# A change to a kernel

A Trainium2 kernel in Tile for eight cores. Each change is traced through the code before it is run; then its result is given, and at the end why.

## The inputs

From the reference program:

~~~python
kernel_name = 'mk_xattn_seq_d1_seqx_r4_890192'
~~~

The reference program's inputs, by name, type and shape, before any split over the cores:

~~~text
x: bfloat16 [4, 1024, 256]
ctx_768: bfloat16 [4, 64, 192]
L0_xattn_Wq1: bfloat16 [256, 1024]
L0_xattn_Wk1: bfloat16 [256, 1024]
L0_xattn_Wv1: bfloat16 [256, 1024]
L0_xattn_Wo1: bfloat16 [1024, 256]
L0_xattn_bo1: bfloat16 [256]
L0_xattn_Wq2: bfloat16 [256, 1024]
L0_xattn_Wk2: bfloat16 [192, 1024]
L0_xattn_Wv2: bfloat16 [192, 1024]
L0_xattn_Wo2: bfloat16 [1024, 256]
L0_xattn_bo2: bfloat16 [256]
L0_xattn_Wp: bfloat16 [256, 2048]
L0_xattn_bp: bfloat16 [2048]
L0_xattn_W2: bfloat16 [1024, 256]
L0_xattn_b2: bfloat16 [256]
L0_xattn_g1: bfloat16 [256]
L0_xattn_be1: bfloat16 [256]
L0_xattn_g2: bfloat16 [256]
L0_xattn_be2: bfloat16 [256]
L0_xattn_g3: bfloat16 [256]
L0_xattn_be3: bfloat16 [256]
~~~

## The kernel

This version passes the check below. Parts that the changes do not touch are left out, as marked.

~~~python
from contextlib import contextmanager
import concourse.bass as bass
import concourse.tile as tile
from concourse import mybir
from concourse.libnrt import PhysicalAddress, get_dma_mask_from_physical
from concourse.masks import make_identity
from concourse.kernels.custom_comms.operand import DstId, remote_transfer
BF = mybir.dt.bfloat16
F32 = mybir.dt.float32
ALU = mybir.AluOpType
ACTF = mybir.ActivationFunctionType
POOL = mybir.EngineType.Pool
PRE = "L0_xattn_"
D = 256
HEADS = 16
HP = HEADS // 2
CTXD = 192
NKEY2 = 64
FF = 1024
TOK = 512
EPS = 1e-5
SCALE = 0.125
PIECES = [[0], [1], [2, 3], [4, 5, 6, 7]]
CHUNKS = [(0, 2), (2, 1), (3, 1)]
FILL_BUDGETS = [0.8, 1.25, 1.25]
STEP_US = 1.15
WARM = 12
SAFE_LO, SAFE_HI = 1e-15, 1e15
GROUP = [list(range(8))]
def input_shard_spec():
    return {
        "x": (("core_a", "core_b"), "hbm", None),
        "ctx_768": (("core_a", "core_b"), None, None),
        PRE + "Wq2": (None, "hbm"),
        PRE + "Wk2": (None, "hbm"),
        PRE + "Wv2": (None, "hbm"),
        PRE + "Wo2": ("hbm", None),
    }
class Op:
    def __init__(self, eng, cost, deps, fn, alloc, free, wait, kind):
        self.eng, self.cost, self.deps, self.fn = eng, cost, deps, fn
        self.alloc, self.free, self.wait, self.kind = alloc, free, wait, kind
        self.end = None
class Chain:
    def __init__(self, name, rank):
        self.name, self.rank, self.ops, self.pos = name, rank, [], 0
        self.psum, self.tiles, self.feed_forward = {}, {}, None
    def add(self, eng, cost, deps, fn, alloc=None, free=None, wait=0.0, kind=None):
        op = Op(eng, cost, deps, fn, alloc, free, wait, kind)
        self.ops.append(op)
        return op
    def groups(self):
        while True:
            if self.pos == len(self.ops):
                if self.feed_forward is None:
                    return
                self.feed_forward(False)
            cost = 0.0
            while self.pos < len(self.ops):
                op = self.ops[self.pos]
                if cost and op.wait >= 0 and (op.eng == "PE" or op.wait):
                    break
                if op.kind == "gelu":
# ... lines 64 to 69 left out
                cost += op.cost if op.eng == "PE" else 1e-3
            w = self.ops[self.pos].wait if self.pos < len(self.ops) else 0.0 if self.feed_forward is None else 1.9
            yield cost, w / 1.6
def flat(t):
    v = t[:]
    names = "abc"[:len(t.shape) - 1]
    return v.rearrange("p " + " ".join(names) + " -> p (" + " ".join(names) + ")")
class Kernel:
    def __init__(self, tc, ins, outs):
        self.tc = tc
        self.nc = tc.nc
        self.w = {k[len(PRE):]: v for k, v in ins.items() if k.startswith(PRE)}
        self.x = ins["x"]
        self.ctx = ins["ctx_768"]
        self.out = outs[0]
    def load(self, eng, name, shape, src):
        t = self.cp.tile(shape, BF, name=name)
        eng.dma_start(out=t[:], in_=src)
        return t
    def loads(self):
        nc, w, cp = self.nc, self.w, self.cp
        sp, act = nc.sync, nc.scalar
        self.xt = cp.tile([128, 4, D], BF, name="xt")
        xs = self.x.rearrange("o (t p) d -> p (o t) d", p=128)
        sp.dma_start(out=self.xt[:, 0:2], in_=xs[:, 0:2])
# ... lines 95 to 98 left out
        self.Wk = cp.tile([128, 2, 1024], BF, name="Wk")
        self.Wq = cp.tile([128, 2, 1024], BF, name="Wq")
        self.Wv = cp.tile([128, 2, 1024], BF, name="Wv")
        self.lnp = {}
        def col(eng, nm, n):
            t = cp.tile([128, n], BF, name="c_" + nm)
            eng.dma_start(out=t[:], in_=w[nm].rearrange("(k p) -> p k", p=128))
            if nm[0] == "g" or nm[:2] == "be":
                f = cp.tile([128, n], F32, name="f_" + nm)
                (nc.scalar.copy if nm[-1] == "1" else nc.gpsimd.tensor_copy)(f[:], t[:])
                t = f
            self.lnp[nm] = t
        def row(eng, nm):
            t = cp.tile([128, D], BF, name="r_" + nm)
            eng.dma_start(out=t[:], in_=w[nm][:].partition_broadcast(128))
            self.lnp[nm] = t
        sp.dma_start(out=self.Wk[:, :, 0:256], in_=wk[:, :, 0:256])
# ... lines 116 to 118 left out
        sp.dma_start(out=self.Wv[:, :, 0:256], in_=wv[:, :, 0:256])
        sp.dma_start(out=self.Wk[:, :, 256:1024], in_=wk[:, :, 256:1024])
        sp.dma_start(out=self.Wv[:, :, 256:1024], in_=wv[:, :, 256:1024])
        sp.dma_start(out=self.Wq[:, :, 256:1024], in_=wq[:, :, 256:1024])
        row(sp, "bo1")
        self.col, self.row = col, row
    def gated(self, name, shape, gate):
        t = self.cp.tile(shape, BF, name=name)
        v = t[0:1, 0, 0:1] if len(shape) == 3 else t[0:1, 0:1]
        self.nc.gpsimd.tensor_copy(v, gate)
        return t
    def loads_1(self, gate):
        nc, w = self.nc, self.w
        sp = nc.sync
        self.ctxt = self.gated("ctxt", [64, CTXD], gate)
        sp.dma_start(out=self.ctxt[:], in_=self.ctx.rearrange("o k d -> (o k) d"))
        self.Wk2 = self.gated("Wk2", [128, 2, 512], gate)
        self.Wv2 = self.gated("Wv2", [128, 2, 512], gate)
        for t, s in ((self.Wk2, w["Wk2"]), (self.Wv2, w["Wv2"])):
            nc.gpsimd.memset(t[64:128, 1, :], 0.0)
            sp.dma_start(out=t[:, 0, :], in_=s[0:128, :])
            sp.dma_start(out=t[0:64, 1, :], in_=s[128:192, :])
        self.Wq2 = self.gated("Wq2", [128, 2, 512], gate)
        sp.dma_start(out=self.Wq2[:], in_=w["Wq2"].rearrange("(k p) n -> p k n", p=128))
        nc.gpsimd.tensor_copy(self.Wo2[0][0:1, 0, 0:1], gate)
        sp.dma_start(out=self.Wo2[0][:], in_=w["Wo2"].rearrange("(k p) n -> p k n", p=128))
    def loads_2(self, gate):
        nc, w = self.nc, self.w
        sp = nc.sync
        def big(nm, k, n):
            t = self.gated(nm, [128, k, n], gate)
            sp.dma_start(out=t[:], in_=w[nm].rearrange("(k p) n -> p k n", p=128))
            return t
        self.Wo1 = big("Wo1", 8, D)
        self.row(sp, "bo2")
        self.col(sp, "g2", 2)
        self.col(sp, "be2", 2)
        self.col(sp, "g3", 2)
        self.col(sp, "be3", 2)
        self.col(sp, "bp", 16)
        self.row(sp, "b2")
        self.Wp = big("Wp", 2, 2048)
        self.W2 = big("W2", 8, D)
    def ps(self, shape, dt=F32):
        tag = self.slot
        if tag is None and self.wide and dt == F32:
            self.wide_n += 1
            tag = (None, "S", "O0", None, "S", "O1")[self.wide_n % 6]
        if tag == "S":
            return self.pS.tile(shape, dt, name="S", tag="S", bufs=2)
        if tag in ("O0", "O1"):
            return self.po.tile(shape, dt, name=tag, tag=tag, bufs=1)
        self.gn += 1
        return self.pg.tile(shape, dt, name="g", tag="g", bufs=2)
    def evac(self, dst, src):
        self.ev_n += 1
        if self.early and self.ev_n % 2:
            self.nc.scalar.copy(dst, src)
        else:
            self.nc.vector.tensor_copy(dst, src)
    def ln_stats(self, src):
        nc, wp = self.nc, self.wp
        n = len(src)
        st = wp.tile([128, 2, 6], F32, name="st", bufs=4)
        mv = wp.tile([128, 2, 2], F32, name="mv", bufs=4)
        ve = wp.tile([128, 2], F32, name="ve", bufs=4)
        rs = wp.tile([128, 2], F32, name="rs", bufs=4)
# ... lines 186 to 189 left out
        nc.vector.tensor_scalar(ve[:, 0:n], mv[:, 0:n, 1], EPS, None, ALU.add)
        nc.gpsimd.tensor_tensor(rs[:, 0:n], ve[:, 0:n], self.mhalf[:, 0:n], op=ALU.pow)
        return src, mv, rs
    def ln_norm(self, lst):
        src, mv, rs = lst
        xns = []
        for i, x in enumerate(src):
            xn = self.wp.tile([128, D], BF, name="xn", bufs=4)
            self.nc.vector.tensor_scalar(xn[:], x, mv[:, i, 0:1], rs[:, i:i + 1], ALU.subtract, ALU.mult)
            xns.append(xn)
        return xns
# ... lines 201 to 216 left out
    def q_proj(self, pi):
        nc = self.nc
        for hp in PIECES[pi]:
            c = slice(hp * 128, (hp + 1) * 128)
            p = self.ps([128, TOK])
            for kt in range(2):
                nc.tensor.matmul(p[:], self.Wq[:, kt, c], self.hT[:, kt, :], start=(kt == 0), stop=(kt == 1))
            self.evac(self.QT[:, hp, :], p[:])
            yield 0.53, 0
# ... lines 226 to 256 left out
    def send_piece(self, pi):
        self.send_pair(self.cc.sems[pi], (self.K[pi], self.V[pi]), 2)
# ... lines 259 to 276 left out
    def qk(self, st):
# ... lines 278 to 282 left out
        W = nit * 128
        per = 512 // W
        q0 = c0 * 128
        S = st["S"] = self.pS.tile([128, 2, 512], F32, name="S", tag="S", bufs=2)
# ... lines 287 to 294 left out
    def exp(self, st):
        P = st["P"] = self.wp.tile([128, 2, 512], BF, name="P", bufs=4)
        self.nc.scalar.activation(P[:], st["S"][:], ACTF.Exp, scale=SCALE)
    def av(self, st):
        t, k, nit = st["t"], st["k"], st["nit"]
        nc = self.nc
        P = st["P"]
        W = nit * 128
        per = 512 // W
        if st["u"] == 0:
            self.O = [self.po.tile([128, 4, 65], F32, name=f"O{q}", tag=f"O{q}", bufs=1) for q in range(2)]
        O = self.O
# ... lines 307 to 320 left out
    def unit_out(self, un):
        nc, wp = self.nc, self.wp
        Os = wp.tile([128, 4, 65], F32, name="Os", bufs=3)
        nc.vector.tensor_copy(Os[:], self.O[0][:])
        nc.vector.tensor_tensor(Os[:], Os[:], self.O[1][:], op=ALU.add)
        rl = self.rl[:, un * 4:(un + 1) * 4]
        nc.vector.reciprocal(rl, Os[:, :, 64])
        on = wp.tile([128, 4, 64], BF, name="on", bufs=4)
        eng = nc.vector if un == 15 else nc.gpsimd
        eng.tensor_tensor(on[:], Os[:, :, 0:64], rl.unsqueeze(2).to_broadcast([128, 4, 64]), op=ALU.mult)
        return on
    def oT_chain(self, st, on, oT):
        nc = self.nc
        pt = self.ps([128, 2, 128], BF)
        for i in range(2):
            nc.tensor.transpose(pt[:, i, :], on[:, 2 * i:2 * i + 2, :].rearrange("p h e -> p (h e)"), self.ident[:])
        hp = st["hp"]
        if st["nit"] == 2:
            nc.vector.tensor_copy(oT[:, hp, :], pt[:].rearrange("p i t -> p (i t)"))
        else:
            nc.vector.tensor_copy(oT[:, hp - 1:hp + 1, 0:128], pt[:])
        yield 0.14, 0
    def cross_chain(self):
        nc, cp = self.nc, self.cp
# ... lines 345 to 363 left out
        Wq2T = cp.tile([128, 4, D], BF, name="Wq2T")
# ... lines 365 to 379 left out
        for kt in range(2):
            p = self.ps([128, 4, 128])
            for hp in range(4):
                nc.tensor.matmul(p[:, hp, :], Wq2T[:, hp, kt * 128:(kt + 1) * 128], self.K2b[:, hp, :],
                                 start=True, stop=True)
            nc.vector.tensor_copy(self.A[0][:, kt, :], p[:].rearrange("p j k -> p (j k)"))
            if kt:
                self.send_pair(self.cc.sems[len(PIECES) + 9], (self.A, self.V2, self.Wo2), 3)
            yield 0.27, 0
    def c_ops(self, ti, oT, oi, after=(), safe=False):
        nc, wp = self.nc, self.wp
        oc = slice(oi * 128, (oi + 1) * 128)
        ch = Chain(f"c{ti}", ti)
        add, P = ch.add, ch.psum
        def tile(nm, shape, dt=BF, tag=None):
            tag = f"{tag or nm}_{ti}"
            if tag not in ch.tiles or ch.tiles[tag][0] != nm:
                ch.tiles[tag] = nm, wp.tile(shape, dt, name=tag, tag=tag, bufs=1)
            return ch.tiles[tag][1]
        def norm(x, extra, dep):
            src = {}
            def stats():
                src["l"] = self.ln_stats([x()])
            def scale():
                src["x"] = self.ln_norm(src["l"])
                nc.gpsimd.tensor_tensor(x(), x(), self.lnp[extra][:], op=ALU.add)
            s0 = add("DVE", 0.8, [dep], stats)
            s1 = add("POOL", 0.6, [s0], lambda: None)
            s2 = add("DVE", 0.33, [s1], scale, wait=3.0)
            return src, s2
        def turn(src, gname, bname, hT, dep, lb):
            def mm():
                P["t"] = self.ps([128, 2, 128], BF)
                for kt in range(2):
                    nc.tensor.transpose(P["t"][:, kt, :], src["x"][0][:, kt * 128:(kt + 1) * 128], self.ident[:])
            def ev(kt, act):
                gc, bc = self.lnp[gname][:, kt:kt + 1], self.lnp[bname][:, kt:kt + 1]
                if act and self.wide:
                    nc.scalar.activation(hT()[:, kt, :], P["t"][:, kt, :], ACTF.Identity, bias=bc, scale=gc)
                else:
                    nc.vector.tensor_scalar(hT()[:, kt, :], P["t"][:, kt, :], gc, bc, ALU.mult, ALU.add)
            t = add("PE", 0.15, [dep], mm, alloc=lb, wait=0.9)
            return [add("DVE", 0.26, [t], lambda: ev(0, 0), free=lb),
                    add("ACT", 0.35, [t], lambda: ev(1, 1), free=lb)]
        def x2():
            return tile("x2", [128, D], F32)[:]
        def x3():
            return tile("x3", [128, D], F32)[:]
        def wo1(lo, hi):
            if lo == 0:
                P["a"] = self.ps([128, D])
            for hp in range(lo, hi):
                nc.tensor.matmul(P["a"][:], oT[:, hp, oc], self.Wo1[:, hp, :], start=(hp == 0), stop=(hp == 7))
        a0 = add("PE", 0.8, [], lambda: wo1(0, 6), alloc="a1")
        a1 = add("PE", 0.27, [a0, *after], lambda: wo1(6, 8), wait=-1)
        a2 = add("DVE", 0.35, [a1], lambda: nc.vector.tensor_tensor(x2(), P["a"][:], self.xb[:, ti, :], op=ALU.add),
                 free="a1")
        src, dep = norm(x2, "bo2", a2)
        def h2T():
            return tile("h2T", [128, 2, 128], tag="hT")
        hs = turn(src, "g2", "be2", h2T, dep, "t2")
        def P2():
            return tile("P2", [128, 8, 128], tag="PG")
        def s2(t):
            P[t] = p = self.ps([128, 4, 128])
            for l in range(4):
                for kt in range(2):
                    nc.tensor.matmul(p[:, l, :], self.A[t][:, kt, l * 128:(l + 1) * 128], h2T()[:, kt, :],
                                     start=(kt == 0), stop=(kt == 1))
        def ex(t):
            nc.scalar.activation(P2()[:, t * 4:(t + 1) * 4, :], P[t][:], ACTF.Exp, scale=SCALE)
        if safe:
            e = [add("PE", 1, hs, lambda: self.cross_safe(h2T(), P2()))] * 2
        else:
            e = []
            for t in range(2):
                m = add("PE", 0.53, hs, lambda t=t: s2(t), alloc=t, wait=0 if t else 1.9)
                e.append(add("ACT", 0.48, [m], lambda t=t: ex(t), free=t, kind="exp"))
        def o2():
            return tile("o2", [128, 8, 2, 64])
        def av2(h0, n):
            P[h0 + 8] = p = self.ps([128, 2 * n, 65])
            for j in range(n):
                nc.tensor.matmul(p[:, 2 * j:2 * j + 2, :], P2()[:, h0 + j, :], self.V2[(h0 + j) // 4][:, (h0 + j) % 4],
                                 start=True, stop=True)
        def nrm(h0, n):
            p = P[h0 + 8]
            o = 64 + ti * 16 + 2 * h0
            rl = self.rl[:, o:o + 2 * n]
            nc.vector.reciprocal(rl, p[:, :, 64])
            nc.vector.tensor_tensor(o2()[:, h0:h0 + n].rearrange("p k h e -> p (k h) e"), p[:, :, 0:64],
                                    rl.unsqueeze(2).to_broadcast([128, 2 * n, 64]), op=ALU.mult)
            if h0 == 6 and not safe:
                self.cross_done += 1
                if self.cross_done == 4:
                    self.send_flag()
        os = []
        for h0, n in ((0, 3), (3, 3), (6, 2)):
            m = add("PE", 0.2, e[:1] if h0 == 0 else e, lambda h0=h0, n=n: av2(h0, n), alloc=h0 + 8,
                    wait=0 if h0 else 1.9)
            os.append(add("DVE", 0.62, [m], lambda h0=h0, n=n: nrm(h0, n), free=h0 + 8))
        def o2T():
            return tile("o2T", [128, 8, 128])
        def to2():
            P["o"] = pt = self.ps([128, 8, 128], BF)
            for hp in range(8):
                nc.tensor.transpose(pt[:, hp, :], o2()[:, hp].rearrange("p h e -> p (h e)"), self.ident[:])
        def eo2(g):
            s = slice(g * 4, (g + 1) * 4)
            (nc.scalar.copy if g and self.wide else nc.vector.tensor_copy)(o2T()[:, s], P["o"][:, s])
        m = add("PE", 0.53, os, to2, alloc="o", wait=1.3)
        eo = [add("DVE", 0.35, [m], lambda: eo2(0), free="o"), add("ACT", 0.48, [m], lambda: eo2(1), free="o")]
        def wo2():
            P["a"] = self.ps([128, D])
            for hp in range(8):
                nc.tensor.matmul(P["a"][:], o2T()[:, hp, :], self.Wo2[hp // 4][:, hp % 4, :], start=(hp == 0), stop=(hp == 7))
        m = add("PE", 1.07, eo, wo2, alloc="a2", wait=2.4)
        dep = add("DVE", 0.35, [m], lambda: nc.vector.tensor_tensor(x3(), P["a"][:], x2(), op=ALU.add), free="a2")
        src, dep = norm(x3, "b2", dep)
        def h3T():
            return tile("h3T", [128, 2, 128], tag="hT")
        hs = turn(src, "g3", "be3", h3T, dep, "t3")
        bp = self.lnp["bp"]
        def u():
            return tile("u", [128, 8, 128])
        def gl():
            return tile("gl", [128, 8, 128], tag="PG")
        def ff(f):
            P[f + 20] = p = self.ps([128, 4, 128])
            for l in range(4):
                for kt in range(2):
                    nc.tensor.matmul(p[:, l, :], self.Wp[:, kt, (f + l) * 128:(f + l + 1) * 128], h3T()[:, kt, :],
                                     start=(kt == 0), stop=(kt == 1))
        def gate(t):
            for l in range(4):
                m = t * 4 + l
                nc.scalar.activation(gl()[:, m, :], P[m - l + 28][:, l, :], ACTF.Gelu, bias=bp[:, m + 8:m + 9])
        def glu(t):
            for l in range(4):
                m = t * 4 + l
                nc.vector.scalar_tensor_tensor(u()[:, m, :], P[m - l + 20][:, l, :], bp[:, m:m + 1], gl()[:, m, :],
                                               op0=ALU.add, op1=ALU.mult)
        def bias(dst, t, f):
            nc.vector.tensor_tensor(dst()[:, t * 4:(t + 1) * 4, :], P[f + 20][:],
                                    bp[:, f:f + 4].unsqueeze(2).to_broadcast([128, 4, 128]), op=ALU.add)
        def w2(t):
            if t == 0:
                P["a"] = self.ps([128, D])
            for kt in range(t * 4, t * 4 + 4):
                nc.tensor.matmul(P["a"][:], u()[:, kt, :], self.W2[:, kt, :], start=(kt == 0), stop=(kt == 7))
        def yo():
            y = tile("y", [128, D])
            nc.vector.tensor_tensor(y[:], P["a"][:], x3(), op=ALU.add)
            (self.gather_safe if safe else self.gather)(ti, y)
        def feed_forward(direct):
            ch.feed_forward = None
            us = []
            if direct:
                gs = []
                for t in range(2):
                    m = add("PE", 0.53, hs, lambda t=t: ff(8 + t * 4), alloc=28 + 4 * t)
                    gs.append(add("ACT", 1.0, [m], lambda t=t: gate(t), free=28 + 4 * t, kind="gelu"))
                for t in range(2):
                    m = add("PE", 0.53, hs, lambda t=t: ff(t * 4), alloc=20 + 4 * t)
                    us.append(add("DVE", 1.06, [m, gs[t]], lambda t=t: glu(t), free=20 + 4 * t))
            else:
                ms = []
                for dst, f0 in ((gl, 8), (u, 0)):
                    for t in range(2):
                        f = f0 + t * 4
                        m = add("PE", 0.53, hs, lambda f=f: ff(f), alloc=f + 20, wait=0 if ms else 1.9)
                        ms.append(add("DVE", 0.62, [m], lambda dst=dst, t=t, f=f: bias(dst, t, f), free=f + 20))
                g = add("ACT", 0.95, ms, lambda: nc.scalar.activation(gl()[:], gl()[:], ACTF.Gelu), kind="gelu")
                us = [add("DVE", 0.62, [g], lambda: nc.vector.tensor_tensor(u()[:], gl()[:], u()[:], op=ALU.mult))] * 2
            m0 = add("PE", 0.53, us[:1], lambda: w2(0), alloc="a3")
            m1 = add("PE", 0.53, [m0, us[1]], lambda: w2(1), wait=-1)
            add("DVE", 0.35, [m1], yo, free="a3")
        ch.feed_forward = feed_forward
        return ch
    def gather(self, ti, y):
        nc, cc = self.nc, self.cc
        g = self.gath[ti]
        sem = cc.sems[len(PIECES) + ti]
        inc = cc.remote_dma_broadcast_einops(g[:], y[:], remote_sem=sem, repeat="R p f -> S p R f")
        cc.wait_inc(sem, inc, acquire=[g[:]])
        ov = self.out.rearrange("b n d -> (b n) d").rearrange("(r t p) d -> p r t d", r=8, p=128)
        nc.sync.dma_start(out=ov[:, :, ti, :], in_=g[:])
    def send_flag(self):
        nc, wp, cc = self.nc, self.wp, self.cc
        t = wp.tile([128, 128], F32, name="ok0", bufs=1)
        ok = wp.tile([128, 128], F32, name="ok1", bufs=1)
        fl = wp.tile([128, 2], BF, name="okf", bufs=1)
        nc.vector.tensor_scalar(t[:], self.rl[:], SAFE_LO, None, ALU.is_ge)
        nc.vector.scalar_tensor_tensor(ok[:], self.rl[:], SAFE_HI, t[:], op0=ALU.is_le, op1=ALU.mult)
        low = wp.tile([128, 1], F32, name="okm", bufs=1)
        nc.vector.tensor_reduce(low[:], ok[:], axis=mybir.AxisListType.X, op=ALU.min)
        nc.vector.tensor_scalar(fl[:], low[:].to_broadcast([128, 2]), -1.0, 1.0, ALU.mult, ALU.add)
        sem = cc.sems[len(PIECES) + 4]
        inc = cc.remote_dma_broadcast_einops(self.flags[:], fl[:], remote_sem=sem, repeat="R p f -> S p R f")
        cc.wait_inc(sem, inc, acquire=[self.flags[:]])
    def unsafe(self):
        nc, cp = self.nc, self.cp
        m = cp.tile([1, 1], F32, name="flm")
        i = cp.tile([1, 1], mybir.dt.int32, name="fli")
        nc.gpsimd.tensor_reduce(m[:], self.flags[:].rearrange("p r f -> p (r f)"),
                                axis=mybir.AxisListType.XYZWC, op=ALU.max)
        nc.gpsimd.tensor_copy(i[:], m[:])
        return nc.values_load(i[0:1, 0:1], min_val=0, max_val=1)
    def cross_safe(self, h2T, P2):
        nc, wp = self.nc, self.wp
        S = self.pS.tile([128, 2, 512], F32, name="S", tag="S", bufs=2)
# ... lines 591 to 595 left out
        mx = wp.tile([128, 16], F32, name="mx2", bufs=1)
        nc.vector.tensor_reduce(mx[:], Sv, axis=mybir.AxisListType.X, op=ALU.max)
        Sm = wp.tile([128, 16, 64], F32, name="Sm", bufs=1)
        nc.vector.tensor_tensor(Sm[:], Sv, mx[:].unsqueeze(2).to_broadcast([128, 16, 64]), op=ALU.subtract)
        Pt = wp.tile([128, 1024], BF, name="Pt", bufs=2)
        nc.scalar.activation(Pt[:], Sm[:].rearrange("p h k -> p (h k)"), ACTF.Exp, scale=SCALE)
        pt = self.ps([128, 8, 128], BF)
        for hp in range(8):
            nc.tensor.transpose(pt[:, hp, :], Pt[:, hp * 128:(hp + 1) * 128], self.ident[:])
        nc.vector.tensor_copy(P2[:], pt[:])
    def gather_safe(self, ti, y):
        nc, cc = self.nc, self.cc
        g, sem = self.gsafe[ti], cc.sems[len(PIECES) + 5 + ti]
        inc = cc.remote_dma_broadcast_einops(g[:], y[:], remote_sem=sem, repeat="R p f -> S p R f")
        cc.wait_inc(sem, inc, acquire=[g[:]])
        ov = self.out.rearrange("b n d -> (b n) d").rearrange("(r t p) d -> p r t d", r=8, p=128)
        nc.sync.dma_start(out=ov[:, :, ti, :], in_=g[:])
    def redo(self):
        nc, wp = self.nc, self.wp
        self.wide = False
        for ti in range(4):
            oT = wp.tile([128, 8, 128], BF, name="oTs", bufs=1)
            for hp in range(8):
                pi = next(i for i, p in enumerate(PIECES) if hp in p)
                k = PIECES[pi].index(hp)
                on = wp.tile([128, 2, 64], BF, name="ons", bufs=2)
                for h in range(2):
                    r = slice(h * 64, (h + 1) * 64)
                    S = self.pS.tile([128, 2, 512], F32, name="S", tag="S", bufs=2)
# ... lines 625 to 628 left out
                    mx = wp.tile([128, 1], F32, name="mx", bufs=2)
                    nc.vector.tensor_reduce(mx[:], Sv, axis=mybir.AxisListType.X, op=ALU.max)
                    nc.vector.tensor_scalar(mx[:], mx[:], -SCALE, None, ALU.mult)
                    Pt = wp.tile([128, 1024], BF, name="Pt", bufs=2)
# ... lines 633 to 636 left out
                    PT = wp.tile([128, 8, 128], BF, name="PTs", bufs=2)
                    nc.vector.tensor_copy(PT[:], pt[:])
                    O = self.po.tile([128, 65], F32, name="O0", tag="O0", bufs=1)
# ... lines 640 to 643 left out
                    l = wp.tile([128, 1], F32, name="ls", bufs=2)
                    nc.vector.reciprocal(l[:], O[:, 64:65])
                    nc.vector.tensor_scalar(on[:, h, :], O[:, 0:64], l[:, 0:1], None, ALU.mult)
                pt = self.ps([128, 128], BF)
                nc.tensor.transpose(pt[:], on[:].rearrange("p h e -> p (h e)"), self.ident[:])
                nc.vector.tensor_copy(oT[:, hp, :], pt[:])
            ch = self.c_ops(ti, oT, 0, safe=True)
            ch.feed_forward(True)
            for op in ch.ops:
                op.fn()
    def fill(self, budget):
        spent = 0.0
        self.credit = min(self.credit + budget, 1.5 * budget)
        self.gn = 0
        while self.credit > 0 and (self.wide or self.gn < 2):
            for ch in self.chains:
                if ch[1] <= self.now:
                    break
            else:
                break
            try:
                cost, delay = next(ch[0])
                delay *= 1.6
                spent += cost
                self.credit -= cost
                ch[1] = self.now + delay
            except StopIteration:
                if ch in self.chains:
                    self.chains.remove(ch)
        return spent
    def finish(self, chains):
        free = {"PE": 0.0, "DVE": 0.0, "ACT": 0.0, "POOL": 0.0}
        banks = {"g": [0.0, 0.0], "S": [0.0, 0.0], "O0": [0.0], "O1": [0.0]}
        held, frees, table = {}, {}, "exp"
        for ch in chains:
            if ch.feed_forward:
                ch.feed_forward(True)
            for op in ch.ops:
                if op.free is not None and op.end is None:
                    frees.setdefault((ch.name, op.free), []).append(op)
        left = [(r, ch, [o for o in ch.ops if o.end is None]) for r, ch in enumerate(chains)]
        exps = [o for _, _, ops in left for o in ops if o.kind == "exp"]
        while any(ops for _, _, ops in left):
            best = None
            for r, ch, ops in left:
                for op in ops:
                    if any(d.end is None for d in op.deps):
                        continue
                    if op.kind == "gelu" and any(e.end is None for e in exps):
                        continue
                    t = max([free[op.eng]] + [d.end + (0.17 if d.eng != op.eng else 0.06) for d in op.deps])
                    if op.kind == "gelu" and table == "exp":
                        t = max(t, max([e.end for e in exps] + [0.0]) + 1.3)
                    if op.alloc is not None:
                        bank = min((max(min(v), 0.0), k) for k, v in banks.items() if v) if any(banks.values()) else None
                        if bank is None:
                            continue
                        t = max(t, bank[0])
                    key = (round(t, 2), r)
                    if best is None or key < best[0]:
                        best = key, t, ch, op, ops
            _, t, ch, op, ops = best
            if op.alloc is not None:
                tag = min((min(v), k) for k, v in banks.items() if v)[1]
                banks[tag].remove(min(banks[tag]))
                held[ch.name, op.alloc] = tag
                self.slot = tag
            if op.kind == "gelu":
                table = "gelu"
            op.fn()
            self.slot, self.on_act = None, False
            op.end = free[op.eng] = t + op.cost
            ops.remove(op)
            if op.free is not None:
                k = (ch.name, op.free)
                frees[k].remove(op)
                if not frees[k] and k in held:
                    banks[held.pop(k)].append(op.end + 0.1)
    def drain_chain(self, name):
        for ch in [c for c in self.chains if c[2] == name]:
            for _ in ch[0]:
                pass
            self.chains.remove(ch)
    def run(self):
        tc, nc = self.tc, self.nc
        with tc.sbuf_pool(name="const", bufs=1) as cp, tc.tile_pool(name="dr", bufs=1, space=bass.MemoryType.DRAM) as dp:
            self.cp = cp
            self.flags = cp.tile([128, 8, 2], BF, name="flags")
            self.gsafe = [dp.tile([128, 8, D], BF, name=f"gsafe{ti}") for ti in range(4)]
            self.ident = cp.tile([128, 128], BF, name="ident")
            self.mhalf = cp.tile([128, 4], F32, name="mhalf")
            self.rl = cp.tile([128, 128], F32, name="rl")
            self.hT = cp.tile([128, 2, TOK], BF, name="hT")
            self.QT = cp.tile([128, 8, TOK], BF, name="QT")
            self.xb = cp.tile([128, 4, D], F32, name="xb")
            self.A = [cp.tile([128, 2, 512], BF, name=f"A{o}") for o in "op"]
            self.K2b = cp.tile([128, 4, 128], BF, name="K2b")
            self.V2 = [cp.tile([128, 4, 2, 65], BF, name=f"Vx{o}") for o in "op"]
            self.Wo2 = [cp.tile([128, 4, D], BF, name=f"Wo2{o}") for o in "op"]
            self.ctxT = cp.tile([128, 2, 64], BF, name="ctxT")
            self.ctxTT = cp.tile([128, 2, 128], BF, name="ctxTT")
            self.K, self.V, self.gath = [], [], []
            for pi, hps in enumerate(PIECES):
                n = len(hps)
                self.K.append([cp.tile([128, n, TOK], BF, name=f"K{pi}{o}") for o in "op"])
                self.V.append([cp.tile([128, 4, n * 130], BF, name=f"V{pi}{o}") for o in "op"])
            for ti in range(4):
                self.gath.append(cp.tile([128, 8, D], BF, name=f"gath{ti}"))
            self.loads()
            warm = cp.tile([128, 512], BF, name="warm")
            nc.vector.memset(warm[:], 0.0)
            nc.vector.memset(self.mhalf[:], -0.5)
            make_identity(nc, self.ident[:])
            for pi, hps in enumerate(PIECES):
                nc.gpsimd.memset(
                    self.V[pi][0][:].rearrange("p j (h e) -> p j h e", e=65)[:, :, :, 64:65], 1.0)
            nc.gpsimd.memset(self.K2b[:], 0.0)
            nc.gpsimd.memset(self.V2[0][:], 0.0)
            for h in range(2):
                nc.gpsimd.memset(self.V2[0][h * 64:(h + 1) * 64, :, h, 64:65], 1.0)
            nc.gpsimd.memset(self.ctxT[64:128, 1, :], 0.0)
            nc.gpsimd.memset(self.ctxTT[64:128, 1, :], 0.0)
            outs = [t[1][:] for t in self.K + self.V + [self.A, self.V2, self.Wo2]] + [t[:] for t in self.gath + self.gsafe + [self.flags]]
            with tc.collective(replica_groups=GROUP, sems=len(PIECES) + 10, shared_outs=outs) as cc:
                self.cc = cc
                with self.pools("m"):
                    with tc.manual_schedule(engines={mybir.EngineType.PE, mybir.EngineType.Activation,
                                                     mybir.EngineType.DVE}):
                        self.emit(warm)
                with tc.If(self.unsafe(), preferred_fallthrough_block=False):
                    with self.pools("r"):
                        self.redo()
    @contextmanager
    def pools(self, tag):
        tc = self.tc
        with (
            tc.sbuf_pool(name="work" + tag, bufs=2) as self.wp,
            tc.psum_pool(name="pS" + tag, bufs=2) as self.pS,
            tc.psum_pool(name="pO" + tag, bufs=1) as self.po,
            tc.psum_pool(name="pG" + tag, bufs=2) as self.pg,
        ):
            yield
    def emit(self, warm):
        nc, wp = self.nc, self.wp
        self.now = self.credit = 0.0
        self.early = self.wide = True
        self.slot, self.on_act = None, False
        self.cross_done = 0
        self.ev_n = self.wide_n = self.gn = 0
        pw = self.po.tile([128, 512], F32, name="O0", tag="O0", bufs=1)
        for _ in range(WARM):
            nc.tensor.matmul(pw[:], warm[:, 0:128], warm[:], start=True, stop=True)
        lst = []
        for a in range(2):
# ... lines 798 to 801 left out
        for _ in range(2):
# ... lines 803 to 812 left out
        self.chains = [[self.proj_chain(pi), 0, f"proj{pi}"] for pi in range(len(PIECES))]
        self.drain_chain("proj0")
        self.wide = False
        def front(n):
            if n < len(steps):
                pi = next(i for i, p in enumerate(PIECES) if steps[n]["hp"] in p)
                self.drain_chain(f"proj{pi}")
                self.qk(steps[n])
                self.exp(steps[n])
# ... lines 822 to 827 left out
        for n, st in enumerate(steps):
# ... lines 829 to 835 left out
            if ci not in oT:
                oT[ci] = wp.tile([128, 8, 256], BF, name="oT")
# ... lines 838 to 857 left out
        self.wide = True
# ... lines 859 to 862 left out
    def start_c(self, ci, ch):
        self.drain_chain(f"oT{ci}")
        self.drain_chain("cross")
        yield from ch.groups()
def kernel(tc, ins, outs):
    Kernel(tc, ins, outs).run()
~~~

## The check

Each version is built for the chip and then run in the instruction-level simulator with its race detector on. The run must end, and the outputs must be finite and agree with the reference within bounds. A version can fail by a data race, a semaphore race, a deadlock, NaN or inf, wrong values, a read of memory that it has not written, or a refusal by the build. The simulator fills memory that was never written with NaN and refuses most reads of bytes that still belong to an earlier tile. Tile gives a tile its slot at its first write; tiles of one tag take their slots in the order in which the code first writes them, while other ready work may be reordered; a deadlock over slots is found when the kernel is built.

## Change 1, to the kernel above

~~~diff
--- before.py
+++ after.py
@@ -1,3 +1,4 @@
+import random
 from contextlib import contextmanager
 import concourse.bass as bass
 import concourse.tile as tile
@@ -25,6 +26,8 @@
 FILL_BUDGETS = [0.8, 1.25, 1.25]
 STEP_US = 1.15
 WARM = 12
+TRIALS = 300
+GATHER_US, STORE_US = 1.46, 1.56
 SAFE_LO, SAFE_HI = 1e-15, 1e15
 GROUP = [list(range(8))]
 def input_shard_spec():
@@ -156,6 +159,7 @@
         self.col(sp, "g3", 2)
         self.col(sp, "be3", 2)
         self.col(sp, "bp", 16)
+        sp.dma_start(out=self.bpr[0:4], in_=w["bp"].rearrange("(g l p) -> l g p", l=4, p=128))
         self.row(sp, "b2")
         self.Wp = big("Wp", 2, 2048)
         self.W2 = big("W2", 8, D)
@@ -412,15 +416,14 @@
                 P["t"] = self.ps([128, 2, 128], BF)
                 for kt in range(2):
                     nc.tensor.transpose(P["t"][:, kt, :], src["x"][0][:, kt * 128:(kt + 1) * 128], self.ident[:])
-            def ev(kt, act):
+            def ev(kt):
                 gc, bc = self.lnp[gname][:, kt:kt + 1], self.lnp[bname][:, kt:kt + 1]
-                if act and self.wide:
+                if self.on_act:
                     nc.scalar.activation(hT()[:, kt, :], P["t"][:, kt, :], ACTF.Identity, bias=bc, scale=gc)
                 else:
                     nc.vector.tensor_scalar(hT()[:, kt, :], P["t"][:, kt, :], gc, bc, ALU.mult, ALU.add)
             t = add("PE", 0.15, [dep], mm, alloc=lb, wait=0.9)
-            return [add("DVE", 0.26, [t], lambda: ev(0, 0), free=lb),
-                    add("ACT", 0.35, [t], lambda: ev(1, 1), free=lb)]
+            return [add("ANY", 0.26, [t], lambda: ev(0), free=lb), add("ANY", 0.26, [t], lambda: ev(1), free=lb)]
         def x2():
             return tile("x2", [128, D], F32)[:]
         def x3():
@@ -469,9 +472,9 @@
             nc.vector.reciprocal(rl, p[:, :, 64])
             nc.vector.tensor_tensor(o2()[:, h0:h0 + n].rearrange("p k h e -> p (k h) e"), p[:, :, 0:64],
                                     rl.unsqueeze(2).to_broadcast([128, 2 * n, 64]), op=ALU.mult)
-            if h0 == 6 and not safe:
+            if not safe:
                 self.cross_done += 1
-                if self.cross_done == 4:
+                if self.cross_done == 12:
                     self.send_flag()
         os = []
         for h0, n in ((0, 3), (3, 3), (6, 2)):
@@ -486,9 +489,9 @@
                 nc.tensor.transpose(pt[:, hp, :], o2()[:, hp].rearrange("p h e -> p (h e)"), self.ident[:])
         def eo2(g):
             s = slice(g * 4, (g + 1) * 4)
-            (nc.scalar.copy if g and self.wide else nc.vector.tensor_copy)(o2T()[:, s], P["o"][:, s])
+            (nc.scalar.copy if self.on_act else nc.vector.tensor_copy)(o2T()[:, s], P["o"][:, s])
         m = add("PE", 0.53, os, to2, alloc="o", wait=1.3)
-        eo = [add("DVE", 0.35, [m], lambda: eo2(0), free="o"), add("ACT", 0.48, [m], lambda: eo2(1), free="o")]
+        eo = [add("ANY", 0.35, [m], lambda: eo2(0), free="o"), add("ANY", 0.35, [m], lambda: eo2(1), free="o")]
         def wo2():
             P["a"] = self.ps([128, D])
             for hp in range(8):
@@ -504,21 +507,20 @@
             return tile("u", [128, 8, 128])
         def gl():
             return tile("gl", [128, 8, 128], tag="PG")
-        def ff(f):
+        def ff(f, biased=False):
             P[f + 20] = p = self.ps([128, 4, 128])
+            if biased:
+                nc.tensor.matmul(p[:].rearrange("p l t -> p (l t)"), self.bpr[:, f // 4, :],
+                                 self.ind[:].rearrange("p l t -> p (l t)"), start=True, stop=False)
             for l in range(4):
                 for kt in range(2):
                     nc.tensor.matmul(p[:, l, :], self.Wp[:, kt, (f + l) * 128:(f + l + 1) * 128], h3T()[:, kt, :],
-                                     start=(kt == 0), stop=(kt == 1))
+                                     start=(kt == 0 and not biased), stop=(kt == 1 and (l == 3 or not biased)))
         def gate(t):
-            for l in range(4):
-                m = t * 4 + l
-                nc.scalar.activation(gl()[:, m, :], P[m - l + 28][:, l, :], ACTF.Gelu, bias=bp[:, m + 8:m + 9])
+            nc.scalar.activation(gl()[:, t * 4:t * 4 + 4, :], P[t * 4 + 28][:], ACTF.Gelu)
         def glu(t):
-            for l in range(4):
-                m = t * 4 + l
-                nc.vector.scalar_tensor_tensor(u()[:, m, :], P[m - l + 20][:, l, :], bp[:, m:m + 1], gl()[:, m, :],
-                                               op0=ALU.add, op1=ALU.mult)
+            nc.vector.tensor_tensor(u()[:, t * 4:t * 4 + 4, :], P[t * 4 + 20][:], gl()[:, t * 4:t * 4 + 4, :],
+                                    op=ALU.mult)
         def bias(dst, t, f):
             nc.vector.tensor_tensor(dst()[:, t * 4:(t + 1) * 4, :], P[f + 20][:],
                                     bp[:, f:f + 4].unsqueeze(2).to_broadcast([128, 4, 128]), op=ALU.add)
@@ -537,11 +539,11 @@
             if direct:
                 gs = []
                 for t in range(2):
-                    m = add("PE", 0.53, hs, lambda t=t: ff(8 + t * 4), alloc=28 + 4 * t)
-                    gs.append(add("ACT", 1.0, [m], lambda t=t: gate(t), free=28 + 4 * t, kind="gelu"))
+                    m = add("PE", 0.75, hs, lambda t=t: ff(8 + t * 4, True), alloc=28 + 4 * t)
+                    gs.append(add("ACT", 0.48, [m], lambda t=t: gate(t), free=28 + 4 * t, kind="gelu"))
                 for t in range(2):
-                    m = add("PE", 0.53, hs, lambda t=t: ff(t * 4), alloc=20 + 4 * t)
-                    us.append(add("DVE", 1.06, [m, gs[t]], lambda t=t: glu(t), free=20 + 4 * t))
+                    m = add("PE", 0.75, hs, lambda t=t: ff(t * 4, True), alloc=20 + 4 * t)
+                    us.append(add("DVE", 0.62, [m, gs[t]], lambda t=t: glu(t), free=20 + 4 * t))
             else:
                 ms = []
                 for dst, f0 in ((gl, 8), (u, 0)):
@@ -553,7 +555,7 @@
                 us = [add("DVE", 0.62, [g], lambda: nc.vector.tensor_tensor(u()[:], gl()[:], u()[:], op=ALU.mult))] * 2
             m0 = add("PE", 0.53, us[:1], lambda: w2(0), alloc="a3")
             m1 = add("PE", 0.53, [m0, us[1]], lambda: w2(1), wait=-1)
-            add("DVE", 0.35, [m1], yo, free="a3")
+            add("DVE", 0.35, [m1], yo, free="a3", kind="y")
         ch.feed_forward = feed_forward
         return ch
     def gather(self, ti, y):
@@ -569,11 +571,12 @@
         t = wp.tile([128, 128], F32, name="ok0", bufs=1)
         ok = wp.tile([128, 128], F32, name="ok1", bufs=1)
         fl = wp.tile([128, 2], BF, name="okf", bufs=1)
-        nc.vector.tensor_scalar(t[:], self.rl[:], SAFE_LO, None, ALU.is_ge)
-        nc.vector.scalar_tensor_tensor(ok[:], self.rl[:], SAFE_HI, t[:], op0=ALU.is_le, op1=ALU.mult)
+        nc.gpsimd.tensor_scalar(t[:], self.rl[:], SAFE_LO, None, ALU.is_ge)
+        nc.gpsimd.tensor_scalar(ok[:], self.rl[:], SAFE_HI, None, ALU.is_le)
+        nc.gpsimd.tensor_tensor(ok[:], ok[:], t[:], op=ALU.mult)
         low = wp.tile([128, 1], F32, name="okm", bufs=1)
         nc.vector.tensor_reduce(low[:], ok[:], axis=mybir.AxisListType.X, op=ALU.min)
-        nc.vector.tensor_scalar(fl[:], low[:].to_broadcast([128, 2]), -1.0, 1.0, ALU.mult, ALU.add)
+        nc.gpsimd.tensor_scalar(fl[:], low[:].to_broadcast([128, 2]), -1.0, 1.0, ALU.mult, ALU.add)
         sem = cc.sems[len(PIECES) + 4]
         inc = cc.remote_dma_broadcast_einops(self.flags[:], fl[:], remote_sem=sem, repeat="R p f -> S p R f")
         cc.wait_inc(sem, inc, acquire=[self.flags[:]])
@@ -672,53 +675,104 @@
                     self.chains.remove(ch)
         return spent
     def finish(self, chains):
-        free = {"PE": 0.0, "DVE": 0.0, "ACT": 0.0, "POOL": 0.0}
-        banks = {"g": [0.0, 0.0], "S": [0.0, 0.0], "O0": [0.0], "O1": [0.0]}
-        held, frees, table = {}, {}, "exp"
-        for ch in chains:
+        ops, home = [], {}
+        for c, ch in enumerate(chains):
             if ch.feed_forward:
                 ch.feed_forward(True)
             for op in ch.ops:
-                if op.free is not None and op.end is None:
-                    frees.setdefault((ch.name, op.free), []).append(op)
-        left = [(r, ch, [o for o in ch.ops if o.end is None]) for r, ch in enumerate(chains)]
-        exps = [o for _, _, ops in left for o in ops if o.kind == "exp"]
-        while any(ops for _, _, ops in left):
-            best = None
-            for r, ch, ops in left:
-                for op in ops:
-                    if any(d.end is None for d in op.deps):
-                        continue
-                    if op.kind == "gelu" and any(e.end is None for e in exps):
-                        continue
-                    t = max([free[op.eng]] + [d.end + (0.17 if d.eng != op.eng else 0.06) for d in op.deps])
-                    if op.kind == "gelu" and table == "exp":
-                        t = max(t, max([e.end for e in exps] + [0.0]) + 1.3)
+                if op.end is None:
+                    home[id(op)] = len(ops)
+                    ops.append((c, op))
+        deps = [[home[id(d)] for d in op.deps if d.end is None] for _, op in ops]
+        outs = [[] for _ in ops]
+        for i, ds in enumerate(deps):
+            for d in ds:
+                outs[d].append(i)
+        tail = [0.0] * len(ops)
+        for i in sorted(range(len(ops)), key=lambda i: -i):
+            tail[i] = ops[i][1].cost + max([tail[o] + 0.15 for o in outs[i]] + [0.0])
+        frees = {}
+        for c, op in ops:
+            if op.free is not None:
+                frees[c, op.free] = frees.get((c, op.free), 0) + 1
+        held = {}
+        best = None
+        for trial in range(TRIALS):
+            rng = random.Random(trial)
+            shift = [rng.uniform(-6, 6) for _ in chains]
+            prio = [tail[i] + shift[ops[i][0]] + rng.uniform(-1.5, 1.5) for i in range(len(ops))]
+            got = self.model(ops, deps, outs, frees, prio)
+            if got and (best is None or got[0] < best[0]):
+                best = got
+        for i, eng, tag in best[1]:
+            self.slot, self.on_act = tag, eng == "ACT"
+            ops[i][1].fn()
+            ops[i][1].end = 0.0
+        self.slot, self.on_act = None, False
+    @staticmethod
+    def model(ops, deps, outs, frees, prio):
+        free = {"PE": 0.0, "DVE": 0.0, "ACT": 0.0, "POOL": 0.0}
+        banks = [(0.0, t) for t in ("O0", "O1", "S", "S", "g", "g")]
+        frees, held = dict(frees), {}
+        table = "exp"
+        end, by = [0.0] * len(ops), [None] * len(ops)
+        need = [len(d) for d in deps]
+        ready = [i for i, n in enumerate(need) if n == 0]
+        seq, ys = [], []
+        while ready:
+            cand = []
+            for i in ready:
+                c, op = ops[i]
+                if op.alloc is not None and not banks:
+                    continue
+                for eng in (("DVE", "ACT") if op.eng == "ANY" else (op.eng,)):
+                    t = free[eng]
+                    for d in deps[i]:
+                        t = max(t, end[d] + (0.17 if by[d] != eng else 0.0 if eng == "PE" else 0.12))
                     if op.alloc is not None:
-                        bank = min((max(min(v), 0.0), k) for k, v in banks.items() if v) if any(banks.values()) else None
-                        if bank is None:
-                            continue
-                        t = max(t, bank[0])
-                    key = (round(t, 2), r)
-                    if best is None or key < best[0]:
-                        best = key, t, ch, op, ops
-            _, t, ch, op, ops = best
+                        t = max(t, min(banks)[0])
+                    cost = op.cost
+                    if eng == "ACT" and op.eng == "ANY":
+                        cost += 0.11
+                    if op.kind in ("exp", "gelu") and op.kind != table:
+                        cost += 1.3
+                    cand.append((t + cost, t, eng, i))
+            if not cand:
+                return None
+            first = min(cand)
+            _, j = max((prio[v[3]], -k) for k, v in enumerate(cand) if v[2] == first[2] and v[1] < first[0])
+            e, t, eng, i = cand[-j]
+            c, op = ops[i]
+            if op.eng == "ANY":
+                e, t, eng, i = min(v for v in cand if v[3] == i)
+            tag = None
             if op.alloc is not None:
-                tag = min((min(v), k) for k, v in banks.items() if v)[1]
-                banks[tag].remove(min(banks[tag]))
-                held[ch.name, op.alloc] = tag
-                self.slot = tag
-            if op.kind == "gelu":
-                table = "gelu"
-            op.fn()
-            self.slot, self.on_act = None, False
-            op.end = free[op.eng] = t + op.cost
-            ops.remove(op)
+                bank = min(banks)
+                banks.remove(bank)
+                tag = held[c, op.alloc] = bank[1]
+            if op.kind in ("exp", "gelu"):
+                table = op.kind
+            if op.kind == "y":
+                ys.append(e)
+            end[i], by[i], free[eng] = e, eng, e
+            seq.append((i, eng, tag))
+            ready.remove(i)
+            for o in outs[i]:
+                need[o] -= 1
+                if need[o] == 0:
+                    ready.append(o)
             if op.free is not None:
-                k = (ch.name, op.free)
-                frees[k].remove(op)
-                if not frees[k] and k in held:
-                    banks[held.pop(k)].append(op.end + 0.1)
+                frees[c, op.free] -= 1
+                if not frees[c, op.free] and (c, op.free) in held:
+                    banks.append((e + 0.1, held.pop((c, op.free))))
+        jobs = sorted((y + 0.8, 0) for y in ys)
+        t = 0.0
+        while jobs:
+            at, store = jobs.pop(0)
+            t = max(t, at) + (STORE_US if store else GATHER_US)
+            if not store:
+                jobs = sorted(jobs + [(t + 2.0, 1)])
+        return t + 0.02 * sum(ys), seq
     def drain_chain(self, name):
         for ch in [c for c in self.chains if c[2] == name]:
             for _ in ch[0]:
@@ -732,6 +786,8 @@
             self.gsafe = [dp.tile([128, 8, D], BF, name=f"gsafe{ti}") for ti in range(4)]
             self.ident = cp.tile([128, 128], BF, name="ident")
             self.mhalf = cp.tile([128, 4], F32, name="mhalf")
+            self.ind = cp.tile([128, 4, 128], BF, name="ind")
+            self.bpr = cp.tile([128, 4, 128], BF, name="bpr")
             self.rl = cp.tile([128, 128], F32, name="rl")
             self.hT = cp.tile([128, 2, TOK], BF, name="hT")
             self.QT = cp.tile([128, 8, TOK], BF, name="QT")
@@ -761,6 +817,8 @@
             nc.gpsimd.memset(self.V2[0][:], 0.0)
             for h in range(2):
                 nc.gpsimd.memset(self.V2[0][h * 64:(h + 1) * 64, :, h, 64:65], 1.0)
+            nc.gpsimd.memset(self.bpr[:], 0.0)
+            nc.gpsimd.tensor_copy(self.ind[:], self.ident[:, 0:4].unsqueeze(2).to_broadcast([128, 4, 128]))
             nc.gpsimd.memset(self.ctxT[64:128, 1, :], 0.0)
             nc.gpsimd.memset(self.ctxTT[64:128, 1, :], 0.0)
             outs = [t[1][:] for t in self.K + self.V + [self.A, self.V2, self.Wo2]] + [t[:] for t in self.gath + self.gsafe + [self.flags]]
~~~

### Trace

1. Hunks in order.
 - `import random`, `TRIALS`, `GATHER_US`, `STORE_US`: constants used at build time.
 - `loads_2`: one more SP load into `self.bpr[0:4]` from `bp`.
 - `turn`, `eo2`: the evacuations become `"ANY"` ops and pick their engine from `self.on_act`.
 - `nrm`: `cross_done` counts every call, up to 12.
 - `ff`: an optional bias matmul opens the bank. `gate` and `glu` become one instruction each.
 - `feed_forward(True)`: new costs and `ff(..., True)`; `yo` gets `kind="y"`.
 - `send_flag`: most operations move to GpSimd.
 - `finish`/`model`: a randomised list scheduler replaces the greedy one; tags `g`, `S`, `O0`, `O1`.
 - `run`: `ind` and `bpr`, each [128,4,128] BF, with a memset and a copy.

2. `bpr` contents. `nc.gpsimd.memset(self.bpr[:], 0.0)` covers all 128 partitions and stands in `run` ahead of `emit`. The load then replaces rows 0 to 3: `"(g l p) -> l g p"` with l=4, p=128 splits 2048 values into g=4, so the source is [4,4,128] and matches `bpr[0:4]`. The innermost run is 128 contiguous values. `bp` is already loaded into a BF tile on the same queue by `self.col(sp, "bp", 16)`, so there is no cast. Memset, load and matmul touch one tile, and Tile orders them. Do rows 4 to 127 hold NaN? No, the memset wrote them.

3. `ind` contents. `self.ident[:, 0:4].unsqueeze(2).to_broadcast([128, 4, 128])` gives `ind[p,l,t]` = 1 if p=l, else 0. `make_identity(nc, self.ident[:])` comes earlier in `run`. Both operands are SBUF, legal for GpSimd.

4. Bias matmul. The stationary operand `self.bpr[:, f // 4, :]` is [128,128] and the moving one is [128,512]; the output is 512 fp32, one bank. out[m, l*128+t] = sum over p of bpr[p,f//4,m]*ind[p,l,t] = bp[((f//4)*4+l)*128+m].
 - f=8: g=2, column 8+l, which the old `bp[:, m + 8:m + 9]` used for t=0.
 - f=12: g=3, columns 12 to 15.
 - f=0 and f=4: columns 0 to 3 and 4 to 7, as in the old `glu`.
 The values agree.

5. Accumulation bits. With `biased`, the first matmul has `start=True` over the whole bank and sets the bits of all 512 columns. The other eight have `start=(kt == 0 and not biased)` = False, so each adds. The Trainium skill (PSUM page) says that a matmul without first_mm adds where the bit is set, and that a first_mm clears the whole bank. Does some l restart the bank and lose the bias of another l? No start is True after the first. The group stops at l=3, kt=1, the last matmul. Unbiased, the stop is `kt == 1` for each l, as before. Two live tiles never share a bank, so no other group can clear these bits.

6. Readers. `gate(t)` reads `P[t*4+28]`: `ff(8)` stores key 28 and `ff(12)` stores 32. `glu(t)` reads 20 and 24, stored by `ff(0)` and `ff(4)`. `glu` has one PSUM input and one SBUF input, which the limit of one PSUM tensor input on VectorE allows. The non-direct path calls `ff(f=f)` unbiased and adds the bias in `bias()`, so no bias is applied twice. In `redo`, `ch.feed_forward(True)` uses the biased form with the same constant tiles, still allocated there.

7. `"ANY"` ops outside `finish`. In `groups` and `redo`, `on_act` is False: `emit` sets it, and `finish` resets it at its end. So both halves run on DVE. `groups` uses `op.eng` only in a comparison with `"PE"` in the printed lines; lines 64 to 69 are left out. On ACT, Identity with [128,1] F32 bias and scale is the form the old wide path used. Halves of one bank read by ACT and DVE fall under Tile's same-bank ordering.

8. `cross_done`. Four chains times three `nrm` calls is 12, reached once, whichever call is last. The old count at h0=6 would have been early if the new order put an h0=3 call of the chain after it; counting all closes that. Every `rl` slice of the cross part is written by then. `cross_safe` chains do not count.

9. `send_flag` on GpSimd. `rl`, `t`, `ok`, `low` and `fl` are all SBUF. The old fused product (rl<=HI)*t becomes compare plus multiply: same value. `tensor_reduce` along X stays on DVE, then -1*low+1 on Pool. Could DVE, waiting for Pool, form a cycle? The Pool operations read `rl`, written by DVE earlier in code; `low` follows. Later DVE work does not feed them. The flag's operations read no gathered tile, so they cannot depend on the waits on gathers.

10. Identical programs on every core. `random.Random(trial)` is seeded, and `id()` serves only as a dictionary key, so the chosen sequence is deterministic. Gather semaphores stay indexed by `ti`; their order may differ from before but is the same on all eight cores.

11. Scheduler mechanics. `need` counts the unfinished dependencies and each executed op decrements them, duplicates on both sides alike, so `seq` is topological. `cand[-j]` with j=-k is `cand[k]`. The first candidate always satisfies `v[1] < first[0]`, since all costs are positive. An op already run has `end` set, so `home[id(d)]` is not asked for it. An `after` op outside the listed chains would give a KeyError; the old loop required such ops to have ended or to be listed too. A trial with no candidate returns None; 300 trials with random shifts make `best` staying None improbable.

12. Bank reuse. First alloc: `min(banks)` = (0.0,"O0"); then O1, S, S, g, g. A tag returns to `banks` only when the last freeing op is appended to `seq`, so in code order the old tile's readers precede the new tile's first write. Example: `t2` has two frees, so its tag returns after both `ev` calls. Does a random order put PE behind its own later release? No, as release precedes allocation in `seq`, and `seq` is the program order of the manually scheduled engines. Banks left live at entry (`O0`, `O1`, `S`) are the uncertain point: the model offers them at time 0.0, as the old one did, and a last `unit_out` emitted inside `finish` could stand behind DVE work that depends on the new tile. The emission of that unit is in the left-out `emit` lines, so this is not settled.

13. Tile reuse by name. `hT_{ti}` holds h2T, then h3T. A call of `h2T()` after h3T would make a fresh unwritten tile; `s2` precedes through e, os, eo and the second norm. `PG`: `gate` depends on hs of t3, hence on every `av2`. `P["a"]` and `P["t"]` are likewise rewritten only after their earlier readers, along dependencies. Exp after Gelu across chains only costs table loads. SBUF grows by 2 KiB per partition, small.

14. Weighing. No printed line produces a failure. The riskiest new access is the bias matmul's read of all of `bpr`, closed by the memset before the four-row load; its accumulation is closed by `start=(kt == 0 and not biased)`. What remains is a slot deadlock through the new emission order at entry to `finish`, which depends on unseen lines. The forecast is a pass.

Verdict before the run: it passes the check (chance of passing: 77 in 100).

### Result

The version passed the check.

## Why change 1 passed

A near version read memory that it had not written, or went out of bounds:

~~~text
concourse.bass_interp.WorkerFailure: Worker process crashed during simulation: 1 (exit code 1), 2 (exit code 1), 5 (exit code 1), 6 (exit code 1), 7 (exit code 1), 8 (exit code 1)
Worker 1 raised RuntimeError: Attempt to read data for sbuf tensor rl_108 (id: 11) accessed memory that's partially uninitialized
(The other workers' errors are in this exception's `raised`, and on stderr.)
~~~

From that version to this one:

~~~diff
--- before.py
+++ after.py
@@ -473,7 +473,7 @@
             nc.vector.tensor_tensor(o2()[:, h0:h0 + n].rearrange("p k h e -> p (k h) e"), p[:, :, 0:64],
                                     rl.unsqueeze(2).to_broadcast([128, 2 * n, 64]), op=ALU.mult)
-            if h0 == 6 and not safe:
+            if not safe:
                 self.cross_done += 1
-                if self.cross_done == 4:
+                if self.cross_done == 12:
                     self.send_flag()
         os = []
~~~

The easiest place to break is `send_flag`, which reads all of `self.rl[:]`. No printed line clears that tile. Columns 0 to 63 come from `unit_out`; the rest come from `nrm`, at `o = 64 + ti * 16 + 2 * h0`, in slices of 6, 6 and 4 for each of four chains. Tile orders a read only behind writes issued before it in the code, so `send_flag` must be emitted after the last of the twelve `nrm` calls.

In the kernel before the change, counting `h0 == 6` four times was enough. `groups` walks `ch.ops` in order, and the old `finish` took the earliest start, and equal starts in list order; the `av2` matmul of h0=6 never came before those of h0=0 and 3, so within a chain the `nrm` of h0=6 came last.

The new `model` picks among candidates by `prio`, with `rng.uniform(-1.5, 1.5)` for each op. The three `nrm` ops share their successors and cost, so h0=6 may precede h0=0 or 3. The near version kept `== 4` under this scheduler, and the run stopped on `rl_108`, "partially uninitialized". The message names the tensor, not the reader; the likely reader is the first `tensor_scalar` of `send_flag`. Counting every call, `self.cross_done == 12`, makes the send follow all twelve in any order. The rule comes from the code and the message.

On a chip. No chip run of this version is shown, and a pass in the simulator leaves that open.

The trace in hindsight. The forecast was right. Step 8 decided it: four chains times three calls is 12, and the old count "would have been early" if h0=3 followed h0=6. 

Step 8 left two things out: it did not show that the random `prio` really allows that order, nor what kept the old kernel safe. Step 14 then named the bias matmul as the riskiest access instead of the `rl` read.

The pass settles, for the build and the simulator, step 12's doubt over banks live at entry to `finish`, and step 11's over a missing schedule. Step 7 rested partly on left-out lines of `groups`, step 12 on those of `emit`. Step 11's "improbable" was a guess.

To carry over. When a fixed emission order gives way to a randomised schedule, check each counter that triggers a read of a shared tile: it must count every writer whose order the new schedule may change, not only the one that used to be last.
